# Four-layer graph network: attention, edge sums, relations, convolutions, normalisation

A Trainium2 kernel in raw Bass, and a series of changes to it. Each change is traced through the code, then its result is given.

The kernel keeps the node features as 25 tiles of 128 nodes in `X` and `HB` and runs the layers as a series of blocks. Projection blocks put matmuls on the tensor engine, copy the PSUM results into a five-slot `stage` on the scalar engine (in the relation layer the vector engine takes half), and store `stage` to DRAM from the sync queue. Aggregation blocks bring edge rows into a 16-slot `ring`, by gathers from the gpsimd queue or by sync-queue loads, multiply them by one-hot matrices on the tensor engine, and add the results into `acc` on the vector engine. Within a block, order between engines comes from hand-written semaphore waits, most with thresholds that grow with the loop index. Several semaphores start with a credit, such as `pe.sem_inc(s_c, 5)`, that lets the first tiles pass before any slot has been released.

## The inputs

The reference program's inputs, by name, type and shape:

~~~text
x: float32 [3125, 256]
src: int32 [50000]
dst: int32 [50000]
edge_attr_128: float32 [50000, 128]
edge_type_8: int32 [50000]
edge_weight: float32 [50000]
node_vec1: float32 [3125, 1]
node_vec1_n2: float32 [3125, 1]
L0_gnn_W1: float32 [256, 256]
L0_gnn_al1: float32 [4, 64]
L0_gnn_ar1: float32 [4, 64]
L0_gnn_W2: float32 [256, 256]
L0_gnn_al2: float32 [4, 64]
L0_gnn_ar2: float32 [4, 64]
L1_gnn_z_in: float32 [512, 256]
L1_gnn_z_out: float32 [512, 256]
L1_gnn_W_cent: float32 [1, 256]
L1_gnn_b_cent: float32 [256]
L1_gnn_W_vor: float32 [1, 256]
L1_gnn_b_vor: float32 [256]
L1_gnn_W_sum: float32 [128, 256]
L1_gnn_b_sum: float32 [256]
L2_gnn_weight: float32 [8, 8192]
L3_gnn_c1_w1: float32 [256, 256]
L3_gnn_c1_b1: float32 [256]
L3_gnn_c1_w2: float32 [256, 256]
L3_gnn_c1_b2: float32 [256]
L3_gnn_c1_g: float32 [256]
L3_gnn_c1_b: float32 [256]
L3_gnn_bn1_g: float32 [256]
L3_gnn_bn1_b: float32 [256]
L3_gnn_c2_w1: float32 [256, 256]
L3_gnn_c2_b1: float32 [256]
L3_gnn_c2_w2: float32 [256, 256]
L3_gnn_c2_b2: float32 [256]
L3_gnn_c2_g: float32 [256]
L3_gnn_c2_b: float32 [256]
L3_gnn_bn2_g: float32 [256]
L3_gnn_bn2_b: float32 [256]
~~~

## The kernel

This version passes the check below. Parts that the changes do not touch are left out, as marked.

~~~python
from contextlib import ExitStack
import concourse.bass as bass
from concourse import mybir
ALU = mybir.AluOpType
ACT = mybir.ActivationFunctionType
AX = mybir.AxisListType
F32 = mybir.dt.float32
I32 = mybir.dt.int32
BF16 = mybir.dt.bfloat16
P = 128
N = 3125
E = 50000
D = 256
HEADS = 4
HD = D // HEADS
KD = D // P
AD = 128
RELS = 8
NT = -(-N // P)
NP = NT * P
EC = -(-E // P) + 1
EP = EC * P
S = EC + NT - 1
RING = 16
TURNS = S // RING
HALF = RING // 2
PAD_NODE = NP - 1
BIG = 1.0e30
LN_EPS = 1e-5
BN_EPS = 1e-5
RW = 264
W_GAT = D + HEADS + 1
AW = 130
ACCW = 264
assert EC % 28 == 0 and S % RING == 0 and S <= 4 * P
class Signal:
    def __init__(self, sem):
        self.sem = sem
        self.at = 0
def gnn_program(nc, t, out):
    life = ExitStack()
    def sb(name, shape, dt=F32, scope=None):
        return (scope or life).enter_context(nc.sbuf_tensor(name, shape, dt))
    def psum(name, shape, dt=F32, scope=None):
        return (scope or life).enter_context(nc.psum_tensor(name, shape, dt))
    phase_sems = []
    def sem(name):
        phase_sems.append(nc.alloc_semaphore(name))
        return phase_sems[-1]
    def lasting_sem(name):
        return life.enter_context(nc.semaphore(name))
# ... lines 52 to 55 left out
    def dram(name, shape, dt=F32):
        return nc.dram_tensor(name, shape, dt, kind="Internal").ap()
# ... lines 58 to 62 left out
    X = sb("X", [P, NT, D])
    HB = sb("HB", [P, NT, D])
# ... lines 65 to 96 left out
            def _(dve):
                with dve.Fori(0, NT) as n:
                    dve.bn_stats(stats[:, n, 0:6], X[:, n, :])
                dve.drain()
                for n in range(NT):
                    dve.bn_aggr(mv[:, n, :], stats[:, n, 0:6])
                dve.drain()
                dve.tensor_scalar(rstd[:, :], mv[:, :, 1], LN_EPS, None, ALU.add).then_inc(s_mv, 1)
                dve.wait_ge(s_sqrt, 1)
                dve.reciprocal(rstd[:, :], rstd[:, :])
                dve.drain()
                dve.scalar_tensor_tensor(out=shift[:, :], in0=mv[:, :, 0], scalar=-1.0, in1=rstd[:, :],
                                         op0=ALU.mult, op1=ALU.mult).then_inc(s_sc, 1)
            @block.scalar
            def _(act):
                act.wait_ge(s_mv, 1)
                act.activation(rstd[:, :], rstd[:, :], ACT.Sqrt).then_inc(s_sqrt, 1)
                act.wait_ge(s_sc, 1)
                with act.Fori(0, NT) as n:
                    act.activation(HB[:, n, :], X[:, n, :], ACT.Relu, bias=shift[:, bass.ds(n, 1)],
                                   scale=rstd[:, bass.ds(n, 1)])
# ... lines 118 to 123 left out
                def _(pe):
                    pe.sem_inc(s_c, 5)
                    for i in range(5):
                        for k in range(5):
                            pe.wait_ge(s_c, 5 * i + (k + 1))
                            for c in range(halves):
                                last = pe.transpose(pt[k][:, c * P:(c + 1) * P],
                                                    src[:, 5 * i + k, c * P:(c + 1) * P], ident[:, :])
                            last.then_inc(s_t, 1)
                @block.scalar
                def _(act):
                    with act.Fori(0, 5) as i:
                        for k in range(5):
                            act.wait_ge(s_t, 5 * i + (k + 1))
                            act.activation(dst[:, :, bass.ds((5 * i + k) * P, P)],
                                           pt[k][:, 0:halves * P].rearrange("p (c m) -> p c m", c=halves),
                                           ACT.Copy).then_inc(s_c, 1)
    def aggregate(tag, table, index, acc, kind):
        width = {"gat": W_GAT, "edge": D, "attr": AW - 1}[kind]
        NHOT, NPS = 4, 4
# ... lines 144 to 146 left out
        with ExitStack() as scope:
# ... lines 148 to 153 left out
            if kind == "attr":
                @block.sync
                def _(sp):
                    rows = attr_d.rearrange("(s p) f -> p s f", p=P)
                    with sp.Fori(0, TURNS) as i:
                        for h in range(2):
                            sp.wait_ge(step_done.sem, RING * i + (done0 + HALF * (h + 1)))
                            sp.dma_start(ring[:, h * HALF:(h + 1) * HALF, 0:AW],
                                         rows[:, bass.ds(RING * i + h * HALF, HALF), :])\
                              .then_inc(rows_ready[h].sem, 16)
            else:
                @block.scalar
                def _(act):
                    with act.Fori(0, TURNS) as i:
                        for h in range(2):
                            s0 = RING * i + h * HALF
                            act.wait_ge(step_done.sem, RING * i + (done0 + HALF * (h + 1)))
                            if kind == "gat":
                                act.copy(ring[:, h * HALF:(h + 1) * HALF, D:D + HEADS],
                                         exS[:, bass.ds(s0, HALF), :])
                            act.copy(islot[:, h * HALF:(h + 1) * HALF], index[:, bass.ds(s0, HALF)])\
                               .then_inc(index_ready.sem, 1)
                @block.gpsimd
                def _(pool):
                    if kind == "gat":
                        pool.memset(ring[:, :, D + HEADS:W_GAT], 1.0)
                    pool.drain()
                    pool.sem_inc(s_init, 1)
                    with pool.Fori(0, TURNS) as i:
                        for h in range(2):
                            pool.wait_ge(index_ready.sem, 2 * i + (idx0 + h + 1))
                            pool.sem_inc(s_init, 1)
                            for k in range(h * HALF, (h + 1) * HALF):
                                pool.indirect_dma_start(
                                    out=ring[:, k, 0:D], out_offset=None, in_=table,
                                    in_offset=bass.IndirectOffsetOnAxis(ap=islot[:, k:k + 1], axis=0),
                                ).then_inc(ring_ready[k].sem, 16)
            @block.vector
            def _(dve):
                regs = [dve.alloc_register(f"{tag}_tile{k}") for k in range(RING)]
                def add_step(s, node_tile, k):
                    dve.wait_ge(step_done.sem, s + (done0 + RING + 1))
                    dve.wait_ge(added.sem, s + (add0 + NPS))
                    dve.tensor_tensor(acc[:, node_tile, 0:width], acc[:, node_tile, 0:width],
                                      ps[k % NPS][:, 0:width], ALU.add).then_inc(added.sem, 1)
                def turn(i):
                    base = RING * i
                    late = None
# ... lines 202 to 228 left out
                LAG = 2
                dve.memset(acc[:, :, :], 0.0)
                dve.drain()
                with dve.Fori(0, TURNS) as i:
                    turn(i)
            @block.tensor
            def _(pe):
                pe.sem_inc(step_done.sem, RING)
                pe.sem_inc(added.sem, NPS)
                with pe.Fori(0, TURNS) as i:
                    for k in range(RING):
                        s = RING * i + k
                        pe.wait_ge(operands_ready.sem, s + (ops0 + 1))
                        if kind == "edge":
                            pe.wait_ge(ring_ready[k].sem, 16 * i + (ready[k] + 16))
                        pe.wait_ge(added.sem, s + (add0 + 1))
                        pe.matmul(ps[k % NPS][:, 0:width], hot[:, k % NHOT, :], ring[:, k, 0:width],
                                  start=True, stop=True).then_inc(step_done.sem, 1)
        for r in (rows_ready if kind == "attr" else ring_ready):
            r.at += 16 * TURNS
# ... lines 249 to 258 left out
    with ExitStack() as scope:
# ... lines 260 to 271 left out
        QC = EC // 4
# ... lines 273 to 343 left out
            def _(pe):
                pe.wait_ge(s_pool, 1)
                pe.wait_ge(s_int, 1)
                for n in range(8):
                    lo = (src_lo, dst_lo)[n // 4]
                    if n >= 2:
                        pe.wait_ge(s_loc, n - 1)
                    pe.transpose(pl[n % 2][0:QC, 0:P], lo[:, (n % 4) * QC:(n % 4 + 1) * QC], ident[:, :])\
                      .then_inc(s_lot, 1)
# ... lines 353 to 356 left out
    with ExitStack() as scope:
# ... lines 358 to 369 left out
        NG = [min(P, S - P * g) for g in range(4)]
        tables = [t["src"], t["dst"], t["type"], t["weight"]]
        with nc.Block() as block:
            @block.sync
            def _(sp):
                sp.dma_start(last_i[0:1, :], t["dst"].rearrange("(e p) -> e p", p=P)[:, P - 1].unsqueeze(0),
                             allow_slow_non_contiguous=True).then_inc(s_sl, 16)
            @block.vector
            def _(dve):
# ... lines 379 to 407 left out
                dve.drain()
                dve.sem_inc(s_fl, 1)
                for n in range(16):
                    q, g = n // 4, n % 4
# ... lines 412 to 421 left out
            def _(pe):
                pe.wait_ge(s_sp, 1)
                pe.matmul(pc[0:NT, 0:EC], ones[0:1, 0:NT], last_f[0:1, :], start=True, stop=True)\
                  .then_inc(s_sp, 1)
                pe.wait_ge(s_cmp, 1)
                pe.matmul(pr[:, 0:S], ones[0:NT - 1, :], passed[0:NT - 1, :], start=True, stop=True)
                for g in range(4):
                    last = pe.matmul(pc[0:NG[g], g:g + 1], passed[0:NT - 1, g * P:g * P + NG[g]],
                                     ones[0:NT - 1, 0:1], start=True, stop=True)
                last.then_inc(s_nrow, 1)
                pe.wait_ge(s_fl, 1)
                for n in range(16):
                    q, g = n // 4, n % 4
                    if n >= 4:
                        pe.wait_ge(s_cp, n - 3)
                    pe.transpose(pt[n % 4][:, 0:NG[g]], rows_f[0:NG[g], q, g, :], ident[0:NG[g], 0:NG[g]])\
                      .then_inc(s_tr, 1)
            @block.gpsimd
            def _(pool):
                pool.wait_ge(s_idx, 1)
                for q in range(4):
                    for g in range(4):
                        dst = rows_i[0:NG[g], q, g, :] if q < 3 else rows_f[0:NG[g], 3, g, :]
                        pool.indirect_dma_start(
                            out=dst, out_offset=None, in_=tables[q].rearrange("(e p) -> e p", p=P),
                            in_offset=bass.IndirectOffsetOnAxis(ap=edge_tile[0:NG[g], g:g + 1], axis=0),
                        ).then_inc(s_gr, 16)
    s_tot, s_pre, s_nst, s_end, s_bst, s_arow = (sem("attr_totals"), sem("attr_prefix"), sem("attr_steps"),
                                                 sem("attr_ends"), sem("attr_cmp"), sem("attr_tiles"))
    with ExitStack() as scope:
# ... lines 452 to 466 left out
        with nc.Block() as block:
            @block.vector
            def _(dve):
# ... lines 470 to 495 left out
                dve.drain()
                with dve.Fori(0, NT) as n:
                    dve.tensor_copy(here[:, :], mask[:, :, n])
                    dve.drain()
# ... lines 500 to 510 left out
            def _(pe):
                pe.wait_ge(s_tot, 1)
                pe.matmul(pp[:, 0:NT], before[:, :], total[:, :], start=True, stop=True)
                pe.matmul(pp[:, NT:2 * NT], ones[:, :], total[:, :], start=True, stop=True)
                pe.matmul(pp[0:NT, 64:65], total[:, :], ones[:, 0:1], start=True, stop=True)\
                  .then_inc(s_pre, 1)
                pe.wait_ge(s_nst, 1)
                pe.matmul(pq[0:NT, 0:1], upto[0:NT, 0:NT], col_f[0:NT, 0:1], start=True, stop=True)\
                  .then_inc(s_end, 1)
                pe.wait_ge(s_bst, 1)
                pe.matmul(px[:, 0:S], ones[0:NT - 1, :], passed[0:NT - 1, :], start=True, stop=True)\
                  .then_inc(s_arow, 1)
    el_er = sb("el_er", [P, 2, NT, HEADS], scope=edges)
    slot_free, scattered = Signal(lasting_sem("slot_free")), [Signal(lasting_sem(f"scattered{k}")) for k in range(14)]
    staged = [Signal(lasting_sem(f"staged{h}")) for h in range(2)]
    described = Signal(lasting_sem("described"))
    def gat_project(tag, w, al, ar):
        s_w, s_p, s_c = sem(tag + "_w"), sem(tag + "_p"), sem(tag + "_c")
        s_dot = sem(tag + "_dot")
        stored = [sem(f"{tag}_st{k}") for k in range(5)]
        with ExitStack() as scope:
            HT = sb(tag + "_HT", [P, KD, NP], scope=scope)
            to_feature_major(tag + "_t", HB, HT, KD)
            W = sb(tag + "_W", [P, KD, D], scope=scope)
# ... lines 535 to 538 left out
            with nc.Block() as block:
                @block.sync
                def _(sp):
                    sp.dma_start(W[:, :, :], w.rearrange("(c p) m -> p c m", p=P)).then_inc(s_w, 16)
                    for q, a in enumerate((al, ar)):
                        sp.dma_start(aa[:, q, :], a.rearrange("h d -> (h d)").unsqueeze(0)
                                     .to_broadcast([P, D])).then_inc(s_w, 16)
                    rows = feat_d.rearrange("(n p) f -> n p f", p=P)
                    with sp.Fori(0, 5) as i:
                        for k in range(5):
                            sp.wait_ge(s_c, 5 * i + (k + 6))
                            sp.dma_start(rows[5 * i + k, :, :], stage[:, k, :]).then_inc(stored[k], 16)
                    for k in range(5):
                        sp.wait_ge(stored[k], 16 * 5)
                @block.tensor
                def _(pe):
                    pe.sem_inc(s_c, 5)
                    pe.wait_ge(s_w, 48)
                    for i in range(5):
                        for k in range(5):
                            pe.wait_ge(s_c, 5 * i + (k + 1))
                            for c in range(KD):
                                last = pe.matmul(pf[k][:, 0:D], HT[:, c, bass.ds((5 * i + k) * P, P)],
                                                 W[:, c, :], start=(c == 0), stop=(c == KD - 1))
                            last.then_inc(s_p, 1)
                @block.scalar
                def _(act):
                    with act.Fori(0, 5) as i:
                        for k in range(5):
                            act.wait_ge(s_p, 5 * i + (k + 1))
                            act.wait_ge(stored[k], 16 * i)
                            act.wait_ge(s_dot, 5 * i + (k + 1))
                            act.copy(stage[:, k, :], pf[k][:, 0:D]).then_inc(s_c, 1)
                @block.vector
                def _(dve):
                    dve.wait_ge(s_w, 48)
                    dve.sem_inc(s_dot, 5)
                    with dve.Fori(0, 5) as i:
                        for k in range(5):
                            dve.wait_ge(s_c, 5 * i + (k + 6))
                            for q in range(2):
                                dve.tensor_tensor(prod[:, q, :], stage[:, k, :], aa[:, q, :], ALU.mult)
                            dve.drain()
                            for q in range(2):
                                last = dve.reduce_sum(el_er[:, q, 5 * i + k, :],
                                                      prod[:, q, :].rearrange("p (h d) -> p h d", h=HEADS),
                                                      AX.X)
                            last.then_inc(s_dot, 1)
                            dve.wait_ge(s_dot, 5 * i + (k + 1 + 5))
    def gat_weights(tag, first_turn):
        CH = EC // 4
        s_tab, s_took = sem(tag + "_table"), sem(tag + "_took")
        lo_ready = [sem(f"{tag}_lo{k}") for k in range(7)]
        s_hot, s_look, s_pick = sem(tag + "_hot"), sem(tag + "_look"), sem(tag + "_pick")
        s_e, s_l1, s_l2, s_tr, s_ex, s_exw, s_rows, s_xt, s_xc = (
            sem(tag + x) for x in ("_e", "_l1", "_l2", "_tr", "_ex", "_exw", "_rows", "_xt", "_xc"))
        sc0 = [c.at for c in scattered]
        st0, de0 = [c.at for c in staged], described.at
        with ExitStack() as scope:
            e = sb(tag + "_e", [P, EC, HEADS], scope=scope)
            m = sb(tag + "_m", [P, EC, HEADS], scope=scope)
            tab = sb(tag + "_tab", [P, 3, 2 * NT * HEADS], BF16, scope)
            rest = sb(tag + "_rest", [P, 2 * NT * HEADS], scope=scope)
            inner = ExitStack()
# ... lines 603 to 611 left out
            def _(sp):
                with sp.Fori(0, 7) as i:
                    for k in range(14):
                        c = 14 * i + k
                        sp.wait_ge(s_hot, c + 1)
                        for q in range(2):
                            sp.dma_start(lo[:, k % 7, q, :],
                                         lo_d[q, bass.ds(4 * c, 4), :].rearrange("j p -> (j p)")
                                         .unsqueeze(0).to_broadcast([P, 4 * P]))\
                              .then_inc(lo_ready[k % 7], 16)
            @block.scalar
            def _(act):
                with act.Fori(0, 14) as i:
                    for h in range(2):
                        j0 = 14 * i + (14 * first_turn + 7 * h)
                        for k in range(7 * h, 7 * h + 7):
                            act.wait_ge(scattered[k].sem, 16 * i + sc0[k])
                        act.dma_start(abuf[:, 7 * h:7 * h + 7, 0:AD], attr_v[:, bass.ds(j0, 7), :])\
                           .then_inc(staged[h].sem, 16)
                        act.copy(abuf[:, 7 * h:7 * h + 7, AD + 1], src_lo[:, bass.ds(j0, 7)])
                        act.copy(aslot[:, 7 * h:7 * h + 7], attr_pos[:, bass.ds(j0, 7)])\
                           .then_inc(described.sem, 1)
            @block.gpsimd
            def _(pool):
                pool.memset(abuf[:, :, AD], 1.0)
                pool.drain()
                with pool.Fori(0, 14) as i:
                    for h in range(2):
                        pool.wait_ge(staged[h].sem, 16 * i + (st0[h] + 16))
                        pool.wait_ge(described.sem, 2 * i + (de0 + h + 1))
                        pool.sem_inc(s_took, 1)
                        for k in range(7 * h, 7 * h + 7):
                            pool.indirect_dma_start(
                                out=attr_d, in_=abuf[:, k, :], in_offset=None,
                                out_offset=bass.IndirectOffsetOnAxis(ap=aslot[:, k:k + 1], axis=0),
                            ).then_inc(scattered[k].sem, 16)
                for k in range(14):
                    pool.wait_ge(scattered[k].sem, sc0[k] + 16 * 14)
            @block.vector
            def _(dve):
                flat = el_er[:, :, :, :].rearrange("p q n h -> p (q n h)")
                dve.tensor_copy(tab[:, 0, :], flat)
                dve.drain()
                dve.tensor_tensor(rest[:, :], flat, tab[:, 0, :], ALU.subtract)
                dve.drain()
# ... lines 657 to 659 left out
                dve.drain()
                dve.tensor_copy(tab[:, 2, :], rest[:, :]).then_inc(s_tab, 1)
                dve.sem_inc(s_hot, 7)
                def pick(c, k):
                    dve.drain()
# ... lines 665 to 671 left out
                    dve.drain()
                    dve.sem_inc(s_pick, 1)
                    for b in range(2):
                        dve.reduce_sum(e[:, bass.ds(4 * c + 2 * b, 2), :],
                                       cand[:, b, :, :].rearrange("p j (n h) -> p j h n", h=HEADS), AX.X)
                def one_hot(c, i, k):
                    dve.wait_ge(lo_ready[k % 7], 64 * i + 32 * (k // 7 + 1))
                    dve.wait_ge(s_look, c + 1 - 2) if not isinstance(c, int) else (
                        dve.wait_ge(s_look, c - 1) if c >= 2 else None)
                    dve.tensor_scalar(hot[:, k % 2, :, :], lo[:, k % 7, :, :], part[:, 0:1], None,
                                      ALU.is_equal).then_inc(s_hot, 1)
                for k in range(14):
                    one_hot(k, 0, k)
                    if k >= 1:
                        pick(k - 1, k - 1)
                with dve.Fori(1, 7) as i:
                    for k in range(14):
                        one_hot(14 * i + k, i, k)
# ... lines 690 to 692 left out
            def _(pe):
                pe.wait_ge(s_tab, 1)
                pe.sem_inc(s_pick, 2)
                with pe.Fori(0, 7) as i:
                    for k in range(14):
                        c = 14 * i + k
# ... lines 699 to 720 left out
            NG = [min(P, S - P * g) for g in range(4)]
            with nc.Block() as block:
                @block.vector
                def _(dve):
# ... lines 725 to 727 left out
                    for way, (reset, source, target) in enumerate(((reset_b, e, m), (reset_e, m, v))):
# ... lines 729 to 739 left out
                        dve.drain()
                        dve.sem_inc(s_l1, 1)
                        dve.wait_ge(s_tr, 2 * way + 1)
                        dve.tensor_copy(carry[:, 0, :], pa[0:HEADS, 0:P])
# ... lines 744 to 753 left out
                        dve.drain()
                        dve.sem_inc(s_l2, 1)
                        dve.wait_ge(s_tr, 2 * way + 2)
                        dve.tensor_copy(carry_p[:, :], pb[:, 0:HEADS])
# ... lines 758 to 769 left out
                def _(act):
                    act.wait_ge(s_e, 1)
                    act.activation(e[:, :, :], e[:, :, :], ACT.Exp).then_inc(s_ex, 1)
                    act.wait_ge(s_ex, 1)
                    act.dma_start(weight_d.rearrange("e (q h) -> (e q) h", h=HEADS)
                                  .rearrange("(p j) h -> p (j h)", p=P),
                                  e[:, :, :].rearrange("p j h -> p (j h)")).then_inc(s_exw, 16)
                @block.gpsimd
                def _(pool):
                    pool.wait_ge(s_exw, 16)
                    for g in range(4):
                        pool.indirect_dma_start(
                            out=rows[0:NG[g], g, :], out_offset=None, in_=weight_d,
                            in_offset=bass.IndirectOffsetOnAxis(ap=edge_tile_k[0:NG[g], g:g + 1], axis=0),
                        ).then_inc(s_rows, 16)
                @block.tensor
                def _(pe):
# ... lines 787 to 795 left out
                    for n in range(16):
# ... lines 797 to 799 left out
                        pe.transpose(px4[n % 4][:, 0:NG[g]],
                                     rows[0:NG[g], g, :].rearrange("s (q h) -> s q h", h=HEADS)[:, :, h],
                                     ident[0:NG[g], 0:NG[g]]).then_inc(s_xt, 1)
        for c in scattered:
            c.at += 16 * 14
        for c in staged:
            c.at += 16 * 14
        described.at += 28
    def gat_finish(tag, acc, residual):
        s_neg, s_exp = sem(tag + "_neg"), sem(tag + "_exp")
        with ExitStack() as scope:
            den = sb(tag + "_den", [P, NT, HEADS], scope=scope)
            neg = sb(tag + "_negs", [P, NT, D], scope=scope)
            with nc.Block() as block:
                @block.vector
                def _(dve):
                    if not residual:
                        dve.tensor_copy(in_deg[:, :], acc[:, :, W_GAT - 1])
                    dve.tensor_scalar(den[:, :, :], acc[:, :, D:D + HEADS], 0.5, None, ALU.max)
                    dve.drain()
                    dve.reciprocal(den[:, :, :], den[:, :, :])
                    dve.drain()
                    with dve.Fori(0, NT) as n:
                        rows = acc[:, n, 0:D].rearrange("p (h d) -> p h d", h=HEADS)
                        dve.tensor_tensor(rows, rows, den[:, n, :].unsqueeze(2)
# ... lines 825 to 840 left out
                def _(act):
                    act.wait_ge(s_neg, 1)
                    act.activation(neg[:, :, :], neg[:, :, :], ACT.Exp).then_inc(s_exp, 1)
    edge_tile_k = sb("edge_tile_k", [P, 4], I32, edges)
    s_et = sem("edge_tile_again")
    with ExitStack() as scope:
        turned = psum("turned_tiles", [P, 512], scope=scope)
        tile_f2 = sb("tile_f2", [1, S], scope=scope)
        with nc.Block() as block:
            @block.vector
            def _(dve):
                dve.tensor_tensor(tile_f2[:, :], step_no[0:1, :], tileS[0:1, :], ALU.subtract)
                dve.drain()
                dve.sem_inc(s_et, 1)
                dve.wait_ge(s_et, 2)
                for g in range(4):
                    ng = min(P, S - P * g)
                    dve.tensor_copy(edge_tile_k[0:ng, g:g + 1], turned[0:ng, g:g + 1])
            @block.tensor
            def _(pe):
                pe.wait_ge(s_et, 1)
                for g in range(4):
                    ng = min(P, S - P * g)
                    last = pe.matmul(turned[0:ng, g:g + 1], tile_f2[:, g * P:g * P + ng], ones[0:1, 0:1],
                                     start=True, stop=True)
                last.then_inc(s_et, 1)
    end_phase()
# ... lines 868 to 873 left out
    with ExitStack() as scope:
        acc = sb("acc_g1", [P, NT, ACCW], scope=scope)
        aggregate("ga1", feat_d, srcS, acc, "gat")
        end_phase()
        gat_finish("gf1", acc, False)
        end_phase()
    gat_project("gp2", t["L0_gnn_W2"], t["L0_gnn_al2"], t["L0_gnn_ar2"])
# ... lines 881 to 884 left out
    with ExitStack() as scope:
        acc = sb("acc_g2", [P, NT, ACCW], scope=scope)
        aggregate("ga2", feat_d, srcS, acc, "gat")
        end_phase()
        gat_finish("gf2", acc, True)
        end_phase()
    layer_norm("ln1")
    end_phase()
    with ExitStack() as scope:
        acc = sb("acc_a", [P, NT, ACCW], scope=scope)
        aggregate("aga", None, None, acc, "attr")
        end_phase()
        s_w1, s_dg, s_zx, s_zr = sem("l1_w"), sem("l1_deg"), sem("l1_index"), [sem(f"l1_z{k}") for k in range(5)]
        s_zt, s_mm, s_sig, s_free = sem("l1_took"), sem("l1_mm"), sem("l1_sig"), sem("l1_free")
        AT = sb("AT", [P, 1, NP], scope=scope)
        to_feature_major("att", acc, AT, 1)
# ... lines 901 to 913 left out
        with nc.Block() as block:
            @block.sync
            def _(sp):
                sp.dma_start(wsum[:, :], t["L1_gnn_W_sum"]).then_inc(s_w1, 16)
                sp.dma_start(bsum[:, :], t["L1_gnn_b_sum"].unsqueeze(0).to_broadcast([P, D])).then_inc(s_w1, 16)
                for q, (v, w, b) in enumerate((("cent", "L1_gnn_W_cent", "L1_gnn_b_cent"),
                                               ("vor", "L1_gnn_W_vor", "L1_gnn_b_vor"))):
                    sp.dma_start(enc_l[0:1, q, :], t[v].unsqueeze(0)).then_inc(s_w1, 16)
                    sp.dma_start(enc_l[1:2, q, :], t["ones"].unsqueeze(0)).then_inc(s_w1, 16)
                    sp.dma_start(enc_r[0:1, q, :], t[w]).then_inc(s_w1, 16)
                    sp.dma_start(enc_r[1:2, q, :], t[b].unsqueeze(0)).then_inc(s_w1, 16)
            @block.gpsimd
            def _(pool):
                with pool.Fori(0, 5) as i:
                    pool.wait_ge(s_zx, i + 1)
                    pool.sem_inc(s_zt, 1)
                    for k in range(5):
                        for q, table in enumerate(("L1_gnn_z_in", "L1_gnn_z_out")):
                            pool.indirect_dma_start(
                                out=zi[:, q, k, :], out_offset=None, in_=t[table],
                                in_offset=bass.IndirectOffsetOnAxis(ap=zslot[:, q, k:k + 1], axis=0),
                            ).then_inc(s_zr[k], 16)
            @block.scalar
            def _(act):
                act.wait_ge(s_dg, 1)
                with act.Fori(0, 5) as i:
                    act.wait_ge(s_free, 5 * i + 5)
                    act.copy(zslot[:, :, :], deg_i[:, :, bass.ds(5 * i, 5)]).then_inc(s_zx, 1)
                    for k in range(5):
                        act.wait_ge(s_mm, 5 * i + (k + 1))
                        act.activation(sig[:, k, :, :], enc_ps[k].rearrange("p (q f) -> p q f", q=2),
                                       ACT.Sigmoid).then_inc(s_sig, 1)
            @block.tensor
            def _(pe):
                pe.wait_ge(s_w1, 160)
                pe.sem_inc(s_free, 5)
                for i in range(5):
                    for k in range(5):
                        cols = bass.ds((5 * i + k) * P, P)
                        pe.wait_ge(s_free, 5 * i + {0: 5, 4: 6}.get(k, k + 1))
                        for q in range(2):
                            pe.matmul(enc_ps[k][:, q * D:(q + 1) * D], enc_l[:, q, cols], enc_r[:, q, :],
                                      start=True, stop=True)
                        pe.matmul(sum_ps[k], AT[:, 0, cols], wsum[:, :], start=True, stop=True)\
                          .then_inc(s_mm, 1)
            @block.vector
            def _(dve):
                dve.tensor_scalar(deg_f[:, 0, :], in_deg[:, :], 511.0, None, ALU.min)
                dve.tensor_scalar(deg_f[:, 1, :], acc[:, :, AD], 511.0, None, ALU.min)
                dve.drain()
                dve.tensor_copy(deg_i[:, :, :], deg_f[:, :, :]).then_inc(s_dg, 1)
                dve.tensor_tensor(X[:, :, :], X[:, :, :], HB[:, :, :], ALU.add)
                dve.wait_ge(s_w1, 160)
                with dve.Fori(0, 5) as i:
                    for k in range(5):
                        n = 5 * i + k
                        dve.drain()
                        dve.wait_ge(s_mm, n + 1)
                        dve.scalar_tensor_tensor(out=tmp[:, 0, :], in0=bsum[:, :],
                                                 scalar=acc[:, n, AD:AD + 1], in1=sum_ps[k],
                                                 op0=ALU.mult, op1=ALU.add)
                        dve.wait_ge(s_zr[k], 32 * i + 32)
                        dve.tensor_tensor(tmp[:, 1, :], zi[:, 0, k, :], zi[:, 1, k, :], ALU.add)
                        dve.drain()
                        dve.tensor_tensor(tmp[:, 0, :], tmp[:, 0, :], tmp[:, 1, :], ALU.add)
                        dve.drain()
                        dve.wait_ge(s_sig, n + 1)
                        dve.tensor_tensor(tmp[:, 1, :], sig[:, k, 0, :], sig[:, k, 1, :], ALU.add)
                        dve.tensor_tensor(X[:, n, :], X[:, n, :], tmp[:, 0, :], ALU.add)
                        dve.drain()
                        dve.tensor_tensor(X[:, n, :], X[:, n, :], tmp[:, 1, :], ALU.add).then_inc(s_free, 1)
    layer_norm("ln2")
    end_phase()
    s_wz, s_wb, s_r = sem("rel_zero"), sem("rel_w"), [sem(f"rel_mm{q}") for q in range(2)]
    s_re = [sem(f"rel_copy{q}") for q in range(2)]
    s_rst = [sem(f"rel_stored{k}") for k in range(5)]
    with ExitStack() as scope:
        HT = sb("HT2", [P, KD, NP], scope=scope)
        to_feature_major("t2", HB, HT, KD)
        blocks = sb("blocks", [P, KD, RELS, P], scope=scope)
        stage = sb("rel_stage", [P, 5, RELS, D], scope=scope)
        SUB = D // 8
        banks = [psum(f"rel_ps{k}", [P, 512], scope=scope) for k in range(4)]
        with nc.Block() as block:
            @block.gpsimd
            def _(pool):
                pool.memset(blocks[:, :, :, :], 0.0).then_inc(s_wz, 1)
            @block.sync
            def _(sp):
                sp.wait_ge(s_wz, 1)
                w = t["L2_gnn_weight"].rearrange("r (b i o) -> b i r o", b=8, i=SUB)
                for b in range(8):
                    at = b % 4 * SUB
                    sp.dma_start(blocks[at:at + SUB, b // 4, :, at:at + SUB], w[b]).then_inc(s_wb, 16)
                rows = rel_d.rearrange("(n p r) f -> n p (r f)", p=P, r=RELS)
                with sp.Fori(0, 5) as i:
                    for k in range(5):
                        for q in range(2):
                            sp.wait_ge(s_re[q], 2 * (5 * i + k) + 4)
                        sp.dma_start(rows[5 * i + k, :, :],
                                     stage[:, k, :, :].rearrange("p r f -> p (r f)")).then_inc(s_rst[k], 16)
                for k in range(5):
                    sp.wait_ge(s_rst[k], 80)
            @block.tensor
            def _(pe):
                pe.wait_ge(s_wb, 128)
                for q in range(2):
                    pe.sem_inc(s_re[q], 2)
                for n in range(NT):
                    for c in range(KD):
                        for g in range(2):
                            pe.wait_ge(s_re[g], 2 * n + (c + 1))
                            pe.matmul(banks[2 * c + g][:, :], HT[:, c, bass.ds(n * P, P)],
                                      blocks[:, c, 4 * g:4 * g + 4, :], start=True, stop=True)\
                              .then_inc(s_r[g], 1)
            def copy_relations(eng, g, copy):
                with eng.Fori(0, 5) as i:
                    for k in range(5):
                        eng.wait_ge(s_rst[k], 16 * i)
                        for c in range(KD):
                            eng.wait_ge(s_r[g], 2 * (5 * i + k) + (c + 1))
                            copy(stage[:, k, 4 * g:4 * g + 4, c * P:(c + 1) * P],
                                 banks[2 * c + g][:, :].rearrange("p (r o) -> p r o", r=4))\
                                .then_inc(s_re[g], 1)
            @block.scalar
            def _(act):
                copy_relations(act, 0, act.copy)
            @block.vector
            def _(dve):
                copy_relations(dve, 1, dve.tensor_copy)
    with ExitStack() as scope:
        acc = sb("acc_r", [P, NT, D], scope=scope)
        aggregate("agr", rel_d, relS, acc, "edge")
        end_phase()
        with nc.Block() as block:
            @block.vector
            def _(dve):
                dve.tensor_tensor(X[:, :, :], X[:, :, :], acc[:, :, :], ALU.add)
    layer_norm("ln3")
    end_phase()
    G = sb("G", [P, KD, NP])
# ... lines 1055 to 1057 left out
    RUNS = [(at, min(512, N - at)) for at in range(0, N, 512)]
    to_feature_major("t3", HB, G, KD)
    def conv_project(tag, w, b):
        s_w, s_p, s_c = sem(tag + "_w"), sem(tag + "_p"), sem(tag + "_c")
        stored = [sem(f"{tag}_st{k}") for k in range(5)]
        with ExitStack() as scope:
            W = sb(tag + "_W", [P, KD, D], scope=scope)
# ... lines 1065 to 1067 left out
            with nc.Block() as block:
                @block.sync
                def _(sp):
                    sp.dma_start(W[:, :, :], w.rearrange("(c p) m -> p c m", p=P)).then_inc(s_w, 16)
                    sp.dma_start(bias[:, :], b.unsqueeze(0)).then_inc(s_w, 16)
                    rows = feat_d.rearrange("(n p) f -> n p f", p=P)
                    with sp.Fori(0, 5) as i:
                        for k in range(5):
                            sp.wait_ge(s_c, 5 * i + (k + 6))
                            sp.dma_start(rows[5 * i + k, :, :], stage[:, k, :]).then_inc(stored[k], 16)
                    for k in range(5):
                        sp.wait_ge(stored[k], 16 * 5)
                @block.tensor
                def _(pe):
                    pe.sem_inc(s_c, 5)
                    pe.wait_ge(s_w, 32)
                    for i in range(5):
                        for k in range(5):
                            pe.wait_ge(s_c, 5 * i + (k + 1))
                            for c in range(KD):
                                pe.matmul(pf[k][:, 0:D], G[:, c, bass.ds((5 * i + k) * P, P)],
                                          W[:, c, :], start=(c == 0), stop=False)
                            pe.matmul(pf[k][:, 0:D], ones[0:1, :], bias[:, :], start=False, stop=True)\
                              .then_inc(s_p, 1)
                @block.scalar
                def _(act):
                    with act.Fori(0, 5) as i:
                        for k in range(5):
                            act.wait_ge(s_p, 5 * i + (k + 1))
                            act.wait_ge(stored[k], 16 * i)
                            act.activation(stage[:, k, :], pf[k][:, 0:D], ACT.Relu).then_inc(s_c, 1)
    def conv_finish(tag, acc, w, b, norms):
        s_w, s_p, s_c = sem(tag + "_w"), sem(tag + "_p"), sem(tag + "_c")
        s_n, s_a = sem(tag + "_norm"), sem(tag + "_applied")
        NC = 8
        CN = NP // NC
        with ExitStack() as scope:
            AT = sb(tag + "_AT", [P, KD, NP], scope=scope)
            to_feature_major(tag + "_t", acc, AT, KD)
            W = sb(tag + "_W", [P, KD, D], scope=scope)
            bias = sb(tag + "_bias", [P, KD], scope=scope)
            gb = sb(tag + "_gb", [P, len(norms), 2, KD], scope=scope)
            pf = [psum(f"{tag}_pf{k}", [P, 512], scope=scope) for k in range(4)]
            n_load = 16 * (2 + 2 * len(norms))
            with nc.Block() as block:
                @block.sync
                def _(sp):
                    sp.dma_start(W[:, :, :], w.rearrange("(c p) m -> p c m", p=P)).then_inc(s_w, 16)
                    sp.dma_start(bias[:, :], b.rearrange("(c p) -> p c", p=P),
                                 allow_slow_non_contiguous=True).then_inc(s_w, 16)
                    for z, (gamma, beta, _) in enumerate(norms):
                        for q, v in enumerate((gamma, beta)):
                            sp.dma_start(gb[:, z, q, :], v.rearrange("(c p) -> p c", p=P),
                                         allow_slow_non_contiguous=True).then_inc(s_w, 16)
                @block.tensor
                def _(pe):
                    pe.wait_ge(s_w, n_load)
                    for u in range(NC * KD):
                        r, c = u // KD, u % KD
                        if u >= 4:
                            pe.wait_ge(s_c, u - 3)
                        for a in range(KD):
                            last = pe.matmul(pf[u % 4][:, 0:CN], W[:, a, c * P:(c + 1) * P],
                                             AT[:, a, r * CN:(r + 1) * CN], start=(a == 0), stop=(a == KD - 1))
                        last.then_inc(s_p, 1)
# ... lines 1133 to 1172 left out
    for z, tag in enumerate(("c1", "c2")):
        conv_project(f"{tag}p", t[f"L3_gnn_{tag}_w1"], t[f"L3_gnn_{tag}_b1"])
        end_phase()
        with ExitStack() as scope:
# ... lines 1177 to 1179 left out
            conv_finish(f"{tag}f", acc, t[f"L3_gnn_{tag}_w2"], t[f"L3_gnn_{tag}_b2"],
                        [(t[f"L3_gnn_{tag}_g"], t[f"L3_gnn_{tag}_b"], True),
                         (t[f"L3_gnn_bn{z + 1}_g"], t[f"L3_gnn_bn{z + 1}_b"], z == 0)])
        end_phase()
    s_t, s_x = sem("out_turned"), sem("out_added")
    s_out = [sem(f"out_stored{k}") for k in range(5)]
    with ExitStack() as scope:
        tmp = sb("out_tmp", [P, 5, D], scope=scope)
        pt = [psum(f"out_pt{k}", [P, 512], scope=scope) for k in range(5)]
        with nc.Block() as block:
            @block.tensor
            def _(pe):
                pe.sem_inc(s_x, 5)
                for i in range(5):
                    for k in range(5):
                        pe.wait_ge(s_x, 5 * i + (k + 1))
                        for c in range(KD):
                            last = pe.transpose(pt[k][:, c * P:(c + 1) * P],
                                                G[:, c, bass.ds((5 * i + k) * P, P)], ident[:, :])
                        last.then_inc(s_t, 1)
            @block.vector
            def _(dve):
                with dve.Fori(0, 5) as i:
                    for k in range(5):
                        n = 5 * i + k
                        dve.wait_ge(s_t, n + 1)
                        dve.tensor_tensor(tmp[:, k, :], pt[k][:, 0:D], HB[:, n, :], ALU.add)
                        dve.drain()
                        dve.scalar_tensor_tensor(out=X[:, n, :], in0=tmp[:, k, :], scalar=0.0,
                                                 in1=X[:, n, :], op0=ALU.max, op1=ALU.add).then_inc(s_x, 1)
            @block.sync
            def _(sp):
                rows = out[0:(NT - 1) * P, :].rearrange("(n p) f -> p n f", p=P)
                for k in range(4):
                    sp.wait_ge(s_x, 5 + 6 * k + 6)
                    sp.dma_start(rows[:, 6 * k:6 * k + 6, :], X[:, 6 * k:6 * k + 6, :]).then_inc(s_out[k], 16)
                sp.wait_ge(s_x, 5 + NT)
                sp.dma_start(out[(NT - 1) * P:N, :], X[0:N - (NT - 1) * P, NT - 1, :]).then_inc(s_out[4], 16)
                for k in range(5):
                    sp.wait_ge(s_out[k], 16)
    life.close()
def kernel(**inputs):
# ... lines 1222 to 1242 left out
    for name in a:
        if name[0] == "L":
            arrays[name] = np.ascontiguousarray(a[name])
    nc = bacc.Bacc("TRN2", target_bir_lowering=False, num_devices=1)
    t = {k: nc.dram_tensor(f"in_{k}", v.shape, mybir.dt.from_np(v.dtype), kind="ExternalInput").ap()
         for k, v in arrays.items()}
    out = nc.dram_tensor("out_0", (N, D), F32, kind="ExternalOutput").ap()
# ... lines 1250 to 1253 left out
~~~

## The check

Each version is built for the chip and then run in the instruction-level simulator with its race detector on. The run must end, and the outputs must be finite and agree with the reference within bounds. A version can fail by a data race (a PSUM bank conflict among them), a semaphore race, a deadlock, NaN or inf, wrong values, a read of memory that it has not written, or a refusal by the build. The simulator fills memory that was never written with NaN and refuses most reads of bytes that still belong to an earlier tile.

## Change 1, to the kernel above

~~~diff
--- before.py
+++ after.py
@@ -1091,11 +1091,15 @@
                               .then_inc(s_p, 1)
                 @block.scalar
                 def _(act):
-                    with act.Fori(0, 5) as i:
+                    def turn(i, first=False):
                         for k in range(5):
                             act.wait_ge(s_p, 5 * i + (k + 1))
-                            act.wait_ge(stored[k], 16 * i)
+                            if not first:
+                                act.wait_ge(stored[k], 16 * i)
                             act.activation(stage[:, k, :], pf[k][:, 0:D], ACT.Relu).then_inc(s_c, 1)
+                    turn(0, first=True)
+                    with act.Fori(1, 5) as i:
+                        turn(i)
     def conv_finish(tag, acc, w, b, norms):
         s_w, s_p, s_c = sem(tag + "_w"), sem(tag + "_p"), sem(tag + "_c")
         s_n, s_a = sem(tag + "_norm"), sem(tag + "_applied")
~~~

In `conv_project`, the scalar engine's first turn is taken out of the loop and issued without its wait on `stored[k]`, and the loop becomes `act.Fori(1, 5)`. Two things are to be checked: whether no store can still be reading `stage` when the first turn writes it, and whether each later turn waits for the previous turn's store of `stage[:, k, :]` before overwriting it.

`stage[:, k, :]` is written by `act.activation` and read by the sync queue's store into `rows`. In turn 0 the wait taken out is `act.wait_ge(stored[k], 16 * i)` with `i` at 0, and any count meets a threshold of 0. The first store of slot `k` stands behind `sp.wait_ge(s_c, 5 * i + (k + 6))`. `pe.sem_inc(s_c, 5)` supplies 5 of that count and the activations of tiles 0 to `k` supply the other `k + 1`, so this store follows the first write. An earlier call leaves no store behind either, because its sync queue ends on `sp.wait_ge(stored[k], 16 * 5)`. The dropped wait ordered nothing.

In the loop `i` runs from 1 to 4. Each slot has its own semaphore, and each store adds 16 to it. The thresholds 16, 32, 48 and 64 are therefore the full counts of all stores from turns 0 to `i - 1`, and the overwrite waits for the last of them. The two parts together still make 25 activations, so `s_p` thresholds run from 1 to 25 and `s_c` reaches 30.

Verdict: it passes the check.

Result: the version passed the check.

## Change 2, to the kernel above

~~~diff
--- before.py
+++ after.py
@@ -926,9 +926,9 @@
             def _(pool):
                 with pool.Fori(0, 5) as i:
                     pool.wait_ge(s_zx, i + 1)
-                    pool.sem_inc(s_zt, 1)
                     for k in range(5):
                         for q, table in enumerate(("L1_gnn_z_in", "L1_gnn_z_out")):
+                            pool.wait_ge(s_zx, 1)
                             pool.indirect_dma_start(
                                 out=zi[:, q, k, :], out_offset=None, in_=t[table],
                                 in_offset=bass.IndirectOffsetOnAxis(ap=zslot[:, q, k:k + 1], axis=0),
@@ -950,7 +950,7 @@
                 for i in range(5):
                     for k in range(5):
                         cols = bass.ds((5 * i + k) * P, P)
-                        pe.wait_ge(s_free, 5 * i + {0: 5, 4: 6}.get(k, k + 1))
+                        pe.wait_ge(s_free, 5 * i + (k + 1))
                         for q in range(2):
                             pe.matmul(enc_ps[k][:, q * D:(q + 1) * D], enc_l[:, q, cols], enc_r[:, q, :],
                                       start=True, stop=True)
@@ -967,8 +967,8 @@
                 with dve.Fori(0, 5) as i:
                     for k in range(5):
                         n = 5 * i + k
-                        dve.drain()
                         dve.wait_ge(s_mm, n + 1)
+                        dve.drain()
                         dve.scalar_tensor_tensor(out=tmp[:, 0, :], in0=bsum[:, :],
                                                  scalar=acc[:, n, AD:AD + 1], in1=sum_ps[k],
                                                  op0=ALU.mult, op1=ALU.add)
@@ -976,8 +976,8 @@
                         dve.tensor_tensor(tmp[:, 1, :], zi[:, 0, k, :], zi[:, 1, k, :], ALU.add)
                         dve.drain()
                         dve.tensor_tensor(tmp[:, 0, :], tmp[:, 0, :], tmp[:, 1, :], ALU.add)
-                        dve.drain()
                         dve.wait_ge(s_sig, n + 1)
+                        dve.drain()
                         dve.tensor_tensor(tmp[:, 1, :], sig[:, k, 0, :], sig[:, k, 1, :], ALU.add)
                         dve.tensor_tensor(X[:, n, :], X[:, n, :], tmp[:, 0, :], ALU.add)
                         dve.drain()
~~~

The change replaces the `s_zt` increment with `s_zx` waits before each gather, makes the tensor engine's `s_free` threshold `5 * i + (k + 1)` throughout, and moves two drains after their waits. Two things are to be checked: whether each gather reads `zslot` only after its turn's copy lands, and whether matmuls into `enc_ps[k]` and `sum_ps[k]` wait for all readers of the PSUM they touch.

`act.copy(zslot[:, :, :], ...)` raises `s_zx` to `i + 1` in turn `i`, and `pool.wait_ge(s_zx, i + 1)` asks for that count before the loop over `k`. The added wait for 1 is met by then, and no printed line waits on `s_zt`. The gathers read their own turn's indices. The moved drains still separate the same vector operations.

`enc_ps[k]` takes `2 * D` = 512 fp32, one bank, and `ACT.Sigmoid` reads it; the vector engine reads `sum_ps[k]`. Under the removed thresholds 5, 2, 3, 4, the credit `pe.sem_inc(s_free, 5)` let tiles 0 to 3 be filled before any release. The Trainium skill's PSUM page gives eight banks and forbids two engines in one bank and quadrant at once, so for that version to pass those four pairs must use all eight. Tile 4 waited for 6, which is tile 0's release: it reuses tile 0's banks.

Now tile 4 asks for 5, which the credit alone supplies. Its first matmul into `enc_ps[4]` can run while the scalar engine reads `enc_ps[0]` in the same bank. Tile 5's threshold drops from 10 to 6 with the same fault, but the tensor engine reaches tile 4 first.

Verdict: it fails with a data race.

Result: the version failed with a data race.

~~~text
PsumBankConflict: PSUM bank conflict (core 0): PE WRITE(l1_banks) and the earlier Activation READ(l1_banks) both use PSUM bank 0, partitions 0-31, and nothing orders them: the earlier instruction is Activation instruction #561 and engine PE is only synchronized with Activation instructions through #559. Two engines may not access one 2048-byte PSUM bank within the same 32-partition quadrant at the same time, reads included and whether or not their bytes overlap (here partitions 0-127 on Activation and 0-127 on PE): the bank is one single-ported RAM per partition and the hardware does not arbitrate. On trn2 the NEFF runs to completion and NRT reports TRAINIUM_NC_ERROR_TYPE_PSUM_COLLISION (NRT_EXEC_COMPLETED_WITH_ERR, code 1004), a colliding read can return corrupted data and a colliding Activation or DVE write is mostly dropped; measured for every pairing of a PE write, an Activation read or write and a DVE read or write in one block, clean across quadrants and across banks. Order the two with a semaphore wait, or put them on different banks. (neuron-cc's scheduler fences such pairs, in a pass concourse does not run; Tile serializes the accesses to each PSUM bank.)
[cut]
~~~

## Change 3, on top of change 1

~~~diff
--- before.py
+++ after.py
@@ -563,12 +563,16 @@
                             last.then_inc(s_p, 1)
                 @block.scalar
                 def _(act):
-                    with act.Fori(0, 5) as i:
+                    def turn(i, first=False):
                         for k in range(5):
                             act.wait_ge(s_p, 5 * i + (k + 1))
-                            act.wait_ge(stored[k], 16 * i)
+                            if not first:
+                                act.wait_ge(stored[k], 16 * i)
                             act.wait_ge(s_dot, 5 * i + (k + 1))
                             act.copy(stage[:, k, :], pf[k][:, 0:D]).then_inc(s_c, 1)
+                    turn(0, first=True)
+                    with act.Fori(1, 5) as i:
+                        turn(i)
                 @block.vector
                 def _(dve):
                     dve.wait_ge(s_w, 48)
@@ -621,7 +625,7 @@
                               .then_inc(lo_ready[k % 7], 16)
             @block.scalar
             def _(act):
-                with act.Fori(0, 14) as i:
+                def turn(i, first=False):
                     for h in range(2):
                         j0 = 14 * i + (14 * first_turn + 7 * h)
                         for k in range(7 * h, 7 * h + 7):
@@ -631,6 +635,9 @@
                         act.copy(abuf[:, 7 * h:7 * h + 7, AD + 1], src_lo[:, bass.ds(j0, 7)])
                         act.copy(aslot[:, 7 * h:7 * h + 7], attr_pos[:, bass.ds(j0, 7)])\
                            .then_inc(described.sem, 1)
+                turn(0, first=True)
+                with act.Fori(1, 14) as i:
+                    turn(i)
             @block.gpsimd
             def _(pool):
                 pool.memset(abuf[:, :, AD], 1.0)
@@ -1027,14 +1034,18 @@
                                       blocks[:, c, 4 * g:4 * g + 4, :], start=True, stop=True)\
                               .then_inc(s_r[g], 1)
             def copy_relations(eng, g, copy):
-                with eng.Fori(0, 5) as i:
+                def turn(i, first=False):
                     for k in range(5):
-                        eng.wait_ge(s_rst[k], 16 * i)
+                        if not first:
+                            eng.wait_ge(s_rst[k], 16 * i)
                         for c in range(KD):
                             eng.wait_ge(s_r[g], 2 * (5 * i + k) + (c + 1))
                             copy(stage[:, k, 4 * g:4 * g + 4, c * P:(c + 1) * P],
                                  banks[2 * c + g][:, :].rearrange("p (r o) -> p r o", r=4))\
                                 .then_inc(s_re[g], 1)
+                turn(0, first=True)
+                with eng.Fori(1, 5) as i:
+                    turn(i)
             @block.scalar
             def _(act):
                 copy_relations(act, 0, act.copy)
~~~

The change peels the first turn from the loops in `gat_project`, `gat_weights` and `copy_relations`, dropping that turn's `stored[k]` and `s_rst[k]` waits but keeping the `scattered[k]` waits. Two things are to be checked: whether no store can still be reading either `stage` buffer when its first turn writes it, and whether the peeled `gat_weights` turn uses the same slices and thresholds as loop turn 0.

In `gat_project` and `copy_relations` the dropped waits had thresholds `16 * i` with `i` at 0, and any count meets 0. Slot `k`'s first store in `gat_project` waits for `s_c` at `k + 6`, the credit of 5 plus the copies of tiles 0 to `k`. In the relation block it waits for both `s_re[q]` at `2 * k + 4`, the credit of 2 plus two copies for each of tiles 0 to `k`. Each first store thus follows the first write of its slot. An earlier `gat_project` call ends with `sp.wait_ge(stored[k], 16 * 5)`. Turns 1 to 4 keep thresholds 16 to 64, the counts of all earlier stores of the slot, and the `s_dot` wait stays in every turn.

In `gat_weights`, `turn(0, first=True)` does not use `first`. `j0` becomes `14 * first_turn + 7 * h`, and the wait becomes `scattered[k].sem` at `sc0[k]`, the values of loop turn 0. With `act.Fori(1, 14)` there are still 14 turns: each `staged[h]` gains 224 and `described` gains 28, as the gpsimd loop's 14 turns and the closing `c.at += 16 * 14` and `described.at += 28` expect.

Verdict: it passes the check.

Result: the version passed the check.
